# A change to a kernel

A Trainium2 kernel in raw Bass. Each change is traced through the code before it is run; then its result is given, and at the end why.

## The inputs

From the reference program:

~~~python
kernel_name = 'mk_xattn_ffn_d4_seqx_r8_81bec6'
~~~

The reference program's inputs, by name, type and shape:

~~~text
x: float32 [32, 128, 128]
ctx_1024: float32 [32, 128, 128]
fside_Bx16_0: float32 [32, 16]
mask_BxS2_if0: int32 [32, 128]
L0_xattn_w_q: float32 [128, 128]
L0_xattn_b_q: float32 [128]
L0_xattn_w_k: float32 [128, 128]
L0_xattn_b_k: float32 [128]
L0_xattn_w_v: float32 [128, 128]
L0_xattn_b_v: float32 [128]
L0_xattn_w_out: float32 [128, 128]
L0_xattn_b_out: float32 [128]
L0_ffn_w_freq_real: float32 [128, 128]
L0_ffn_w_freq_imag: float32 [128, 128]
L0_ffn_bias: float32 [128]
L1_xattn_Wk: float32 [128, 128]
L1_xattn_bk: float32 [128]
L1_xattn_Wv: float32 [128, 128]
L1_xattn_bv: float32 [128]
L1_xattn_Wq: float32 [128, 128]
L1_xattn_bq: float32 [128]
L1_xattn_Woff: float32 [80, 128]
L1_xattn_boff: float32 [80]
L1_xattn_Wo: float32 [128, 128]
L1_xattn_bo: float32 [128]
L1_ffn_gate_w: float32 [8, 128]
L1_ffn_w_up: float32 [8, 384, 128]
L1_ffn_w_down: float32 [8, 128, 192]
L1_ffn_sg_gate: float32 [192, 128]
L1_ffn_sg_up: float32 [192, 128]
L1_ffn_sg_down: float32 [128, 192]
L2_xattn_ln1_w: float32 [128]
L2_xattn_ln1_b: float32 [128]
L2_xattn_ln2_w: float32 [128]
L2_xattn_ln2_b: float32 [128]
L2_xattn_Wq: float32 [128, 1024]
L2_xattn_Wkv: float32 [128, 2048]
L2_xattn_Wout: float32 [1024, 128]
L2_ffn_router_w: float32 [128, 8]
L2_ffn_router_b: float32 [8]
L2_ffn_w1: float32 [8, 128, 1024]
L2_ffn_w2: float32 [8, 512, 128]
L3_xattn_Wq: float32 [128, 128]
L3_xattn_bq: float32 [128]
L3_xattn_Wk: float32 [128, 128]
L3_xattn_bk: float32 [128]
L3_ffn_gate_w: float32 [64, 128]
L3_ffn_gate_bias: float32 [64]
L3_ffn_Wg: float32 [64, 88, 128]
L3_ffn_Wu: float32 [64, 88, 128]
L3_ffn_Wd: float32 [64, 128, 88]
L3_ffn_Sg: float32 [176, 128]
L3_ffn_Su: float32 [176, 128]
L3_ffn_Sd: float32 [128, 176]
~~~

## The kernel

This version passes the check below. Parts that the changes do not touch are left out, as marked.

~~~python
from contextlib import ExitStack
import numpy as np
import concourse.bass as bass
from concourse import mybir
F32 = mybir.dt.float32
BF16 = mybir.dt.bfloat16
I32 = mybir.dt.int32
U16 = mybir.dt.uint16
U32 = mybir.dt.uint32
ALU = mybir.AluOpType
ACT = mybir.ActivationFunctionType
X = mybir.AxisListType.X
ds = bass.ds
P = 128
B = 32
GB = 4
G = B // GB
GT = GB * P
# ... lines 19 to 23 left out
    def __init__(self, sem, per, earlier=0):
        self.sem, self.per, self.credit = sem, per, per + 1 + earlier
    def at(self, g, n):
        return g * self.per + (self.credit + n)
# ... lines 28 to 45 left out
def more(g, b):
    return not isinstance(g, int) or g * GB + b < B
# ... lines 48 to 62 left out
        at = self.words - self.used - words if self.from_end else self.used
# ... lines 64 to 71 left out
        self.bank = [self.psum[:, i * 512:(i + 1) * 512] for i in range(8)]
# ... lines 73 to 97 left out
def layernorm(core, src, start, dst_natural=None, dst_t=None, t_scale=None, t_bias=None, keep=None):
# ... lines 99 to 109 left out
    st = stat.rearrange("p (b s) -> p b s", s=6)
    def dve(v):
# ... lines 112 to 119 left out
        nc.vector.tensor_tensor(mean, st[:, :, 1], st[:, :, 4], ALU.add).then_inc(chain, 1)
        nc.vector.tensor_tensor(delta, st[:, :, 1], st[:, :, 4], ALU.subtract).then_inc(chain, 1)
        nc.vector.tensor_tensor(dev, st[:, :, 2], st[:, :, 5], ALU.add).then_inc(chain, 1)
# ... lines 123 to 178 left out
def stage_attention0(core, arena, start):
    nc, d, bank = core.nc, core.dram, core.bank
    DH, QUADS = P // H, H // GB
# ... lines 182 to 186 left out
    qT, kT = arena.take(GT), arena.take(GT)
# ... lines 188 to 192 left out
    nmT = [arena.take(P, BF16) for _ in range(2)]
# ... lines 194 to 204 left out
    nat = core.shared_counter("att_nat", GB * QUADS, G)
    mx = core.shared_counter("att_mx", GB * QUADS, G)
# ... lines 207 to 209 left out
    st = core.shared_counter("att_st", GB * QUADS, G)
    ex = core.shared_counter("att_ex", GB * QUADS, G)
# ... lines 212 to 224 left out
    def pool(p):
# ... lines 226 to 230 left out
        def prepare(g, b):
            if not more(g, b):
# ... lines 233 to 237 left out
            p.wait_ge(st.sem, st.at(g, (b - GB + 1) * QUADS))
            half = H // 2
            nc.gpsimd.tensor_tensor(
                qm[b % GB][:, half * P:].rearrange("p (h q) -> p h q", h=half),
                qT[:, b % GB * P:(b % GB + 1) * P].unsqueeze(1).to_broadcast([P, half, P]),
# ... lines 243 to 247 left out
    def dve(v):
        fns["dve"](v)
        v.wait_ge(ones_set, 3)
        def mask_q(g, b):
            v.wait_ge(qkv.sem, qkv.at(g, 3 * b + 1))
            v.wait_ge(st.sem, st.at(g, (b - GB + 1) * QUADS))
            half = H // 2
            nc.vector.tensor_tensor(
                qm[b % GB][:, 0:half * P].rearrange("p (h q) -> p h q", h=half),
                qT[:, b % GB * P:(b % GB + 1) * P].unsqueeze(1).to_broadcast([P, half, P]),
                core.head_mask[:, 0:half].unsqueeze(2).to_broadcast([P, half, P]), ALU.mult) \
                .then_inc(qm_v.sem, 1)
        def row_max(g, b, c):
            n = nm[:, b % 2 * H:b % 2 * H + H]
            for t in range(QUADS):
                v.wait_ge(nat.sem, nat.at(g, b * QUADS + t + 1))
                nc.vector.tensor_reduce(n[:, t * 4:t * 4 + 4], bank[t % 2][:, :].rearrange("p (h k) -> p h k", h=4),
                                        X, ALU.max, negate=True).then_inc(mx.sem, 1)
            v.wait_ge(nmt.sem, nmt.at(g, b - 1))
            v.wait_ge(mx.sem, mx.at(g, (b + 1) * QUADS))
            c.link(nc.vector.tensor_copy(nm2[b % 2][:, 0:H], n))
            nc.vector.tensor_tensor(nm2[b % 2][:, H:2 * H], n, nm2[b % 2][:, 0:H], ALU.subtract) \
                .then_inc(nms.sem, 1)
        def normalise(g, b, c):
            v.wait_ge(av.sem, av.at(g, (b + 1) * QUADS))
            o = bank[4 + b % 2][:, 0:H * (DH + 1)].rearrange("p (h e) -> p h e", h=H)
            r = rsum[:, b % 2 * H:b % 2 * H + H]
            c.link(nc.vector.reciprocal(r, o[:, :, DH]))
            v.wait_ge(aot.sem, aot.at(g, b - 1))
            nc.vector.tensor_tensor(ao[:, b % 2 * P:(b % 2 + 1) * P].rearrange("p (h e) -> p h e", h=H),
                                    o[:, :, 0:DH], r.unsqueeze(2).to_broadcast([P, H, DH]), ALU.mult) \
                .then_inc(aon.sem, 1)
# ... lines 280 to 283 left out
        def step(g, b, c):
            if more(g, b + 1):
                row_max(g, b + 1, c)
            if more(g, b + 2):
# ... lines 288 to 290 left out
            normalise(g, b, c)
# ... lines 292 to 294 left out
        row_max(0, 0, c)
# ... lines 296 to 298 left out
    def pe(t):
# ... lines 300 to 302 left out
        def natural(g, b, quads=range(QUADS)):
            t.wait_ge(qm_v.sem, qm_v.at(g, b + 1))
            t.wait_ge(qm_p.sem, qm_p.at(g, b + 1))
            if 0 in quads:
                t.wait_ge(qkv.sem, qkv.at(g, 3 * b + 3))
            for q in quads:
                t.wait_ge(mx.sem, mx.at(g, b * QUADS + q - 1))
                for i in range(4):
                    h = q * 4 + i
                    ins = nc.tensor.matmul(bank[q % 2][:, i * P:(i + 1) * P], qm[b % GB][:, h * P:(h + 1) * P],
                                           kT[:, b % GB * P:(b % GB + 1) * P], start=True, stop=True)
                ins.then_inc(nat.sem, 1)
        def turn_max(g, b):
            t.wait_ge(nms.sem, nms.at(g, b + 1))
            t.wait_ge(nmc.sem, nmc.at(g, b))
            if more(g, b + 1):
                t.wait_ge(qkv.sem, qkv.at(g, 3 * (b + 2)))
            nc.tensor.transpose(bank[7][:, 0:P // 2].bitcast(BF16), nm2[b % 2], core.ident_b).then_inc(nmt.sem, 1)
        def attend(g, b):
            def av_quad(q):
                n = b * QUADS + q
                t.wait_ge(ex.sem, ex.at(g, n + 1))
                if q == 0:
                    t.wait_ge(aon.sem, aon.at(g, b - 1))
                for i in range(4):
                    h = q * 4 + i
                    ins = nc.tensor.matmul(bank[4 + b % 2][:, h * (DH + 1):(h + 1) * (DH + 1)],
                                           pT[q % 2][:, i * P:(i + 1) * P], vaug[:, b % GB, h, :], start=True, stop=True)
                ins.then_inc(av.sem, 1)
            t.wait_ge(nmc.sem, nmc.at(g, b + 1))
            for q in range(QUADS):
                n = b * QUADS + q
                t.wait_ge(ex.sem, ex.at(g, n - 1))
                nc.tensor.matmul(bank[2 + q % 2][:, :], kT[:, b % GB * P:(b % GB + 1) * P],
                                 qm[b % GB][:, q * 4 * P:(q * 4 + 4) * P], start=True, stop=False)
                for i in range(4):
                    h = q * 4 + i
                    ins = nc.tensor.matmul(bank[2 + q % 2][:, i * P:(i + 1) * P], core.sel_head[:, h * P:(h + 1) * P],
                                           nmT[b % 2], start=False, stop=i == 3)
                ins.then_inc(st.sem, 1)
                if more(g, b + 1):
                    natural(g, b + 1, [q])
                if q:
                    av_quad(q - 1)
                if b and q == 1:
                    turn_out(g, b - 1)
                if b and q == 3:
                    project_out(g, b - 1)
            av_quad(QUADS - 1)
        def turn_out(g, b):
            t.wait_ge(aon.sem, aon.at(g, b + 1))
            t.wait_ge(xd.sem, xd.at(g, b))
            nc.tensor.transpose(bank[6][:, 0:P], ao[:, b % 2 * P:(b % 2 + 1) * P], core.ident).then_inc(aot.sem, 1)
        def project_out(g, b):
            t.wait_ge(aoc.sem, aoc.at(g, b + 1))
            nc.tensor.matmul(bank[6][:, P:2 * P], aoT[:, b % 2 * P:(b % 2 + 1) * P], wo, start=True, stop=False)
            nc.tensor.matmul(bank[6][:, P:2 * P], core.ones_row, core.bias["a0_out"], start=False, stop=True) \
                .then_inc(yd.sem, 1)
        def project(g, b):
            t.wait_ge(nmc.sem, nmc.at(g, b - 1))
            t.wait_ge(qkv.sem, qkv.at(g, 3 * b))
            at = ds((g * GB + b) * P, P)
            nc.tensor.matmul(bank[7][:, P:2 * P], wq, xnT[:, at], start=True, stop=True)
            nc.tensor.matmul(bank[7][:, 2 * P:3 * P], wk, ctxT[:, at], start=True, stop=True)
            t.wait_ge(ct.sem, ct.at(g, b + 1))
            nc.tensor.matmul(bank[7][:, 3 * P:4 * P], cT[:, b % GB * P:(b % GB + 1) * P], wv, start=True, stop=False)
            nc.tensor.matmul(bank[7][:, 3 * P:4 * P], core.ones_row, core.bias["a0_v"], start=False, stop=True) \
                .then_inc(proj.sem, 1)
        def step(g, b):
            if more(g, b + 2):
                project(g, b + 2)
            attend(g, b)
            if more(g, b + 1):
                turn_max(g, b + 1)
        project(0, 0)
        project(0, 1)
        natural(0, 0)
# ... lines 380 to 382 left out
        turn_out(G - 1, GB - 1)
        project_out(G - 1, GB - 1)
    def act(a):
# ... lines 386 to 388 left out
        def copy_max(g, b):
            a.wait_ge(nmt.sem, nmt.at(g, b + 1))
            a.wait_ge(st.sem, st.at(g, (b - 1) * QUADS))
            nc.scalar.activation(nmT[b % 2], bank[7][:, 0:P // 2].bitcast(BF16), ACT.Copy).then_inc(nmc.sem, 1)
        def exps(g, b):
            for q in range(QUADS):
                n = b * QUADS + q
                a.wait_ge(st.sem, st.at(g, n + 1))
                a.wait_ge(av.sem, av.at(g, n - 1))
                nc.scalar.activation(pT[q % 2], bank[2 + q % 2][:, :], ACT.Exp, scale=SCALE).then_inc(ex.sem, 1)
                if b and q == 1:
                    copy_ao(g, b - 1)
        def copy_ao(g, b):
            a.wait_ge(aot.sem, aot.at(g, b + 1))
            a.wait_ge(yd.sem, yd.at(g, b - 1))
            nc.scalar.activation(aoT[:, b % 2 * P:(b % 2 + 1) * P], bank[6][:, 0:P], ACT.Copy).then_inc(aoc.sem, 1)
        def copy_qkv(g, b):
            if not more(g, b):
# ... lines 407 to 411 left out
            nc.scalar.activation(qT[:, slot], bank[7][:, P:2 * P], ACT.Identity, bias=bqk[:, 0:1]).then_inc(qkv.sem, 1)
            nc.scalar.activation(kT[:, slot], bank[7][:, 2 * P:3 * P], ACT.Identity, bias=bqk[:, 1:2]) \
# ... lines 414 to 416 left out
        def step(g, b):
            copy_qkv(g, b + 2)
            exps(g, b)
            if more(g, b + 1):
# ... lines 421 to 426 left out
        copy_ao(G - 1, GB - 1)
    return dict(load=load, pool=pool, dve=dve, pe=pe, act=act), [(xd.sem, xd.at(G, 0))]
def stage_fourier_ffn(core, arena, start):
    nc, d, bank = core.nc, core.dram, core.bank
# ... lines 431 to 486 left out
def stage_attention1(core, arena, start):
    nc, d, bank = core.nc, core.dram, core.bank
# ... lines 489 to 492 left out
    QUADS, CH = R // 4, 4
# ... lines 494 to 560 left out
        for sem, n in start:
# ... lines 562 to 592 left out
    def pe(t):
# ... lines 594 to 644 left out
        def project_out(g, b):
            t.wait_ge(cxc.sem, cxc.at(g, b + 1))
            nc.tensor.matmul(bank[7][:, P:2 * P], cxT, wo, start=True, stop=False)
            nc.tensor.matmul(bank[7][:, P:2 * P], core.ones_row, core.bias["a1_out"], start=False, stop=True) \
                .then_inc(yd.sem, 1)
        with t.Fori(0, G) as g:
# ... lines 651 to 671 left out
            for s in range(GB + 2):
                if s < GB:
                    for m in range(QUADS):
# ... lines 675 to 678 left out
                        if m == 2 and s >= 2:
                            project_out(g, s - 2)
# ... lines 681 to 685 left out
                elif s - 2 >= 0:
                    project_out(g, s - 2)
# ... lines 688 to 867 left out
def stage_attention2(core, arena, start):
    nc, d, bank = core.nc, core.dram, core.bank
    x, xnT = core.x, core.xnT
    DH = 64
    TILES = H * DH // P
    QUADS = H // 4
# ... lines 874 to 880 left out
    qT, kT = arena.take(TILES * GT), arena.take(TILES * GT)
# ... lines 882 to 885 left out
    nmT = [arena.take(P, BF16) for _ in range(2)]
# ... lines 887 to 889 left out
    def head(q, i):
        return q // 2 * 8 + 2 * i + q % 2
    def rows_of(buf, h, b):
        part, b = slice(h % 2 * DH, h % 2 * DH + DH), b % GB
        return buf[part, h // 2 * GT + b * P:h // 2 * GT + (b + 1) * P]
    w_in, ctx_in, set_, gain_set = (core.sem(f"a2_{n}") for n in ("w_in", "ctx_in", "set", "gain_set"))
    ln_ctx, ctx_done = layernorm(core, nat_buf, [(ctx_in, 16), (w_in, 48)] + start, dst_t=cnT,
                                 t_scale=lnp[:, 0:1], t_bias=lnp[:, 1:2])
    ln_x, x_done = layernorm(core, x, [ctx_done], dst_natural=nat_buf)
    ln_xx, xx_done = layernorm(core, nat_buf, [x_done], dst_t=xnT, t_scale=lnp[:, 2:3], t_bias=lnp[:, 3:4])
    pj = core.shared_counter("att_pj", 6 * GB, G)
    qd = core.shared_counter("att_qd", 2 * GB, G)
    kvc = core.shared_counter("att_kvc", 4 * GB, G)
    ct = core.shared_counter("att_ct", GB, G)
    nat = core.shared_counter("att_nat", GB * QUADS, G)
    mx = core.shared_counter("att_mx", GB * QUADS, G)
    nms = core.shared_counter("att_nms", GB, G)
    nmt = core.shared_counter("att_nmt", GB, G)
    nmc = core.shared_counter("att_nmc", GB, G)
    st = core.shared_counter("att_st", GB * QUADS, G)
    ex = core.shared_counter("att_ex", GB * QUADS, G)
    av = core.shared_counter("att_av", GB * QUADS, G)
    aon = core.shared_counter("att_aon", GB * QUADS, G)
    aot = core.shared_counter("att_aot", GB * 2, G)
    aoc = core.shared_counter("att_aoc", GB * 2, G)
    yd = core.shared_counter("att_yd", GB, G)
    xd = core.shared_counter("att_xd", GB, G)
    chain = core.shared_counter("att_chain", GB * (1 + QUADS), G)
    def load(s):
        s.dma_start(w, d["a2_w"]).then_inc(w_in, 16)
        s.dma_start(lnp, d["a2_ln"]).then_inc(w_in, 16)
        s.dma_start(shift, d["a2_shift"]).then_inc(w_in, 16)
        s.dma_start(nat_buf, d["ctx"]).then_inc(ctx_in, 16)
    def pool(p):
        for sem, n in start:
            p.wait_ge(sem, n)
        nc.gpsimd.memset(vaug[:, :, :, DH:E1], 1.0).then_inc(set_, 1)
        for t in nm2:
            nc.gpsimd.memset(t, 0.0).then_inc(set_, 1)
        for f in (ln_ctx, ln_x, ln_xx):
            f["pool"](p)
        p.wait_ge(*ctx_done)
        with p.Fori(0, G) as g:
            for b in range(GB):
                p.wait_ge(pj.sem, pj.at(g, 6 * (b - GB + 1)))
                nc.gpsimd.tensor_copy(cT[:, b * P:(b + 1) * P], cnT[:, ds((g * GB + b) * P, P)]).then_inc(ct.sem, 1)
    def dve(v):
        for f in (ln_ctx, ln_x, ln_xx):
            f["dve"](v)
        v.wait_ge(set_, 3)
        nc.vector.tensor_scalar(gain, shift, 1.0, None, ALU.add).then_inc(gain_set, 1)
        v.wait_ge(gain_set, 1)
        def scale_q(g, b, half):
            v.wait_ge(pj.sem, pj.at(g, 6 * b + half + 1))
            for i in range(4):
                t = half * 4 + i
                col = (g * GB + b) * TILES + t
                at = t * GT + b % GB * P
                ins = nc.vector.tensor_scalar(qT[:, at:at + P], bank[6][:, i * P:(i + 1) * P], gain[:, ds(col, 1)],
                                              shift[:, ds(col, 1)], ALU.mult, ALU.add)
            ins.then_inc(qd.sem, 1)
        def row_max(g, b, q):
            n = nm[:, b % 2 * H:b % 2 * H + H]
            v.wait_ge(nat.sem, nat.at(g, b * QUADS + q + 1))
            nc.vector.tensor_reduce(n[:, q * 4:q * 4 + 4], bank[q % 2].rearrange("p (h k) -> p h k", h=4),
                                    X, ALU.max, negate=True).then_inc(mx.sem, 1)
        def split_max(g, b, c):
            n = nm[:, b % 2 * H:b % 2 * H + H]
            v.wait_ge(nmt.sem, nmt.at(g, b - 1))
            v.wait_ge(mx.sem, mx.at(g, (b + 1) * QUADS))
            c.link(nc.vector.tensor_copy(nm2[b % 2][:, 0:H], n))
            nc.vector.tensor_tensor(nm2[b % 2][:, H:2 * H], n, nm2[b % 2][:, 0:H], ALU.subtract) \
                .then_inc(nms.sem, 1)
        def normalise(g, b, q, c):
            n = b * QUADS + q
            v.wait_ge(av.sem, av.at(g, n + 1))
            o = bank[4 + q % 2][:, 0:4 * E1].rearrange("p (h e) -> p h e", h=4)
            r = rsum[:, q % 2 * 4:q % 2 * 4 + 4]
            c.link(nc.vector.reciprocal(r, o[:, :, DH]))
            if q == 0:
                v.wait_ge(aot.sem, aot.at(g, 2 * (b - 1)))
            out = ao[b % 2].rearrange("p (o i s e) -> p o i s e", o=2, i=4, s=2)[:, q // 2, :, q % 2, :]
            nc.vector.tensor_tensor(out, o[:, :, 0:DH], r.unsqueeze(2).to_broadcast([P, 4, DH]), ALU.mult) \
                .then_inc(aon.sem, 1)
        def update(g, b):
            v.wait_ge(yd.sem, yd.at(g, b + 1))
# ... lines 976 to 993 stand in the diff
                scale_q(0, b, half)
        for q in range(QUADS):
            row_max(0, 0, q)
        split_max(0, 0, c)
        step(0, 0, c)
        run_sequences(v, step, chain, c.n)
        update(G - 1, GB - 1)
    def pe(t):
# ... lines 1002 to 1016 stand in the diff
            t.wait_ge(xd.sem, xd.at(g, b - 1))
            nc.tensor.transpose(bank[7][:, 0:P // 2].bitcast(BF16), nm2[b % 2], core.ident_b).then_inc(nmt.sem, 1)
        def project(g, b, k):
            if k == 0:
                t.wait_ge(aoc.sem, aoc.at(g, 2 * (b - 3)))
                t.wait_ge(kvc.sem, kvc.at(g, 4 * b))
            elif k < 3:
                t.wait_ge(qd.sem, qd.at(g, 2 * b + k))
            else:
                t.wait_ge(kvc.sem, kvc.at(g, 4 * b + k - 2))
            if k < 4:
                src, wt = (xnT, wq) if k < 2 else (cnT, wk)
                for i in range(4):
                    tile = k % 2 * 4 + i
                    ins = nc.tensor.matmul(bank[6][:, i * P:(i + 1) * P], wt[:, tile * P:(tile + 1) * P],
                                           src[:, ds((g * GB + b) * P, P)], start=True, stop=True)
            else:
                t.wait_ge(ct.sem, ct.at(g, b + 1))
                ins = nc.tensor.matmul(bank[6], cT[:, b % GB * P:(b % GB + 1) * P], wv[:, k % 2 * GT:(k % 2 + 1) * GT],
                                       start=True, stop=True)
            ins.then_inc(pj.sem, 1)
        def turn_out(g, b, half):
            if half == 0:
                t.wait_ge(aon.sem, aon.at(g, (b + 1) * QUADS))
                t.wait_ge(kvc.sem, kvc.at(g, 4 * (b + 4)) if more(g, b + 3) else kvc.at(G, 0))
            t.wait_ge(aoc.sem, aoc.at(g, 2 * b + half))
            for i in range(4):
                k = half * 4 + i
                ins = nc.tensor.transpose(bank[6][:, i * P:(i + 1) * P], ao[b % 2][:, k * P:(k + 1) * P], core.ident)
            ins.then_inc(aot.sem, 1)
        def project_out(g, b):
            t.wait_ge(aoc.sem, aoc.at(g, 2 * b + 2))
            t.wait_ge(nmc.sem, nmc.at(g, b + 2) if more(g, b + 1) else nmc.at(G, 0))
            t.wait_ge(xd.sem, xd.at(g, b))
            for k in range(TILES):
                ins = nc.tensor.matmul(bank[7][:, 2 * P:3 * P], aoT[:, k * P:(k + 1) * P], wo[:, k * P:(k + 1) * P],
                                       start=k == 0, stop=k == TILES - 1)
            ins.then_inc(yd.sem, 1)
        def av_quad(g, b, q):
            n = b * QUADS + q
            t.wait_ge(ex.sem, ex.at(g, n + 1))
            t.wait_ge(aon.sem, aon.at(g, n - 1))
            for i in range(4):
                ins = nc.tensor.matmul(bank[4 + q % 2][:, i * E1:(i + 1) * E1], pT[q % 2][:, i * P:(i + 1) * P],
                                       vaug[:, b % GB, head(q, i), :], start=True, stop=True)
# ... lines 1062 to 1100 stand in the diff
        turn_out(G - 1, GB - 1, 0)
        turn_out(G - 1, GB - 1, 1)
        project_out(G - 1, GB - 1)
    def act(a):
        for f in (ln_ctx, ln_xx):
            f["act"](a)
        a.wait_ge(set_, 3)
        def copy_max(g, b):
            a.wait_ge(nmt.sem, nmt.at(g, b + 1))
            a.wait_ge(st.sem, st.at(g, (b - 1) * QUADS))
            nc.scalar.activation(nmT[b % 2], bank[7][:, 0:P // 2].bitcast(BF16), ACT.Copy).then_inc(nmc.sem, 1)
        def copy_k(g, b, half):
            a.wait_ge(pj.sem, pj.at(g, 6 * b + half + 3))
            out = kT.rearrange("p (t b k) -> p t b k", b=GB, k=P)[:, half * 4:half * 4 + 4, b % GB, :]
            nc.scalar.activation(out, bank[6].rearrange("p (t k) -> p t k", k=P), ACT.Copy).then_inc(kvc.sem, 1)
        def copy_v(g, b, half):
            a.wait_ge(pj.sem, pj.at(g, 6 * b + half + 5))
            nc.scalar.activation(vaug[:, b % GB, half * H // 2:(half + 1) * H // 2, 0:DH],
                                 bank[6].rearrange("p (h e) -> p h e", e=DH), ACT.Copy).then_inc(kvc.sem, 1)
        def copy_ao(g, b, half):
            a.wait_ge(aot.sem, aot.at(g, 2 * b + half + 1))
            a.wait_ge(yd.sem, yd.at(g, b))
            nc.scalar.activation(aoT[:, half * GT:(half + 1) * GT], bank[6], ACT.Copy).then_inc(aoc.sem, 1)
        def step(g, b):
            for q in range(QUADS):
                n = b * QUADS + q
# ... lines 1127 to 1139 stand in the diff
            for f in (copy_k, copy_v):
                for half in range(2):
                    f(0, b, half)
        copy_max(0, 0)
        step(0, 0)
        run_sequences(a, step)
        copy_ao(G - 1, GB - 1, 0)
        copy_ao(G - 1, GB - 1, 1)
    return dict(load=load, pool=pool, dve=dve, pe=pe, act=act), [(xd.sem, xd.at(G, 0))]
def stage_attention3(core, arena, start):
    nc, d, bank = core.nc, core.dram, core.bank
    x, xnT, ctxT = core.x, core.xnT, core.ctxT
    C1 = P + 1
    w, bqk = arena.take(2 * P), arena.take(2)
    ctxa = arena.take(B * C1)
    qT, kT, pT = arena.take(GT), arena.take(GT), arena.take(GT)
    nm, rsum = arena.take(GB), arena.take(GB)
    nm2, nmT = arena.take(GB * P, BF16), arena.take(GB * P, BF16)
    fns, ln_done = layernorm(core, x, start, dst_t=xnT)
    w_in, set_ = core.sem("a3_w_in"), core.sem("a3_set")
    pj = core.shared_counter("att_pj", 2, G)
    pc = core.shared_counter("att_pc", 2, G)
    nat = core.shared_counter("att_nat", 1, G)
    nms = core.shared_counter("att_nms", 1, G)
    nmt = core.shared_counter("att_nmt", 1, G)
    nmc = core.shared_counter("att_nmc", 1, G)
    st = core.shared_counter("att_st", 1, G)
    ex = core.shared_counter("att_ex", 1, G)
    av = core.shared_counter("att_av", 2, G)
    xd = core.shared_counter("att_xd", 2, G)
    chain = core.shared_counter("att_chain", 4, G)
    def load(s):
        s.dma_start(w, d["a3_w"]).then_inc(w_in, 16)
        s.dma_start(bqk, d["a3_bqk"]).then_inc(w_in, 16)
        s.dma_start(ctxa.rearrange("p (b e) -> p b e", e=C1)[:, :, 0:P], d["ctx"].rearrange("p (b d) -> p b d", d=P)) \
            .then_inc(w_in, 16)
    def pool(p):
        for sem, n in start:
            p.wait_ge(sem, n)
        nc.gpsimd.memset(ctxa.rearrange("p (b e) -> p b e", e=C1)[:, :, P:C1], 1.0).then_inc(set_, 1)
        nc.gpsimd.memset(nm2, 0.0).then_inc(set_, 1)
        fns["pool"](p)
    def pe(t):
        fns["pe"](t)
        t.wait_ge(w_in, 48)
        t.wait_ge(set_, 2)
        t.wait_ge(*ln_done)
        with t.Fori(0, G) as g:
            t.wait_ge(pc.sem, pc.at(g, 0))
            nc.tensor.matmul(bank[0], w[:, 0:P], xnT[:, ds(g * GT, GT)], start=True, stop=True).then_inc(pj.sem, 1)
            nc.tensor.matmul(bank[1], w[:, P:2 * P], ctxT[:, ds(g * GT, GT)], start=True, stop=True) \
                .then_inc(pj.sem, 1)
            t.wait_ge(pc.sem, pc.at(g, 2))
            t.wait_ge(nms.sem, nms.at(g, 0))
            for b in range(GB):
                cols = slice(b * P, (b + 1) * P)
                ins = nc.tensor.matmul(bank[2][:, cols], qT[:, cols], kT[:, cols], start=True, stop=True)
            ins.then_inc(nat.sem, 1)
            t.wait_ge(nms.sem, nms.at(g, 1))
            for b in range(GB):
                cols = slice(b * P, (b + 1) * P)
                ins = nc.tensor.transpose(bank[3].bitcast(BF16)[:, cols], nm2[:, cols], core.ident_b)
            ins.then_inc(nmt.sem, 1)
            t.wait_ge(nmc.sem, nmc.at(g, 1))
            for b in range(GB):
                cols = slice(b * P, (b + 1) * P)
                nc.tensor.matmul(bank[4][:, cols], kT[:, cols], qT[:, cols], start=True, stop=False)
                ins = nc.tensor.matmul(bank[4][:, cols], core.sel_head[:, 0:P], nmT[:, cols], start=False, stop=True)
            ins.then_inc(st.sem, 1)
            t.wait_ge(ex.sem, ex.at(g, 1))
            for pair in range(2):
                t.wait_ge(xd.sem, xd.at(g, pair - 1))
                for i in range(2):
                    b = pair * 2 + i
                    ins = nc.tensor.matmul(bank[5 + pair][:, i * C1:(i + 1) * C1], pT[:, b * P:(b + 1) * P],
                                           ctxa[:, ds((g * GB + b) * C1, C1)], start=True, stop=True)
                ins.then_inc(av.sem, 1)
    def act(a):
        fns["act"](a)
        a.wait_ge(w_in, 48)
        with a.Fori(0, G) as g:
            a.wait_ge(st.sem, st.at(g, 0))
            for i, dst in enumerate((qT, kT)):
# ... lines 1223 to 1225 left out
            nc.scalar.activation(nmT, bank[3].bitcast(BF16)[:, 0:GT], ACT.Copy).then_inc(nmc.sem, 1)
            a.wait_ge(st.sem, st.at(g, 1))
            a.wait_ge(av.sem, av.at(g, 0))
            nc.scalar.activation(pT, bank[4], ACT.Exp).then_inc(ex.sem, 1)
    def dve(v):
# ... lines 1231 to 1233 left out
        with v.Fori(0, G) as g:
            c = Chain(v, chain, g)
            v.wait_ge(nat.sem, nat.at(g, 1))
# ... lines 1237 to 1252 left out
        self.core, self.e, self.steps = core, experts, steps
# ... lines 1254 to 1385 left out
def stage_experts(tag, make_router, experts, top_k, shared, width, rows, quads, router_bias=None):
    TILES = -(-(B * P * top_k + experts * (P - 1)) // P)
    TILES = -(-TILES // (4 * quads)) * 4 * quads
# ... lines 1389 to 1394 left out
    def stage(core, arena, start):
        nc, d, bank = core.nc, core.dram, core.bank
# ... lines 1397 to 1405 left out
        natural = arena.take(B * P)
# ... lines 1407 to 1425 left out
        fns, ln_done = layernorm(core, x, start, dst_t=xnT, keep=natural)
# ... lines 1427 to 1472 left out
        gathered = [natural[:, i * K2 * P:(i + 1) * K2 * P] for i in range(2)]
        before = scratch[:, 0:B * experts]
# ... lines 1475 to 1490 left out
        def sp(s):
            def places_to(g, i, sig):
                s.dma_start(index[i], place[:, ds((2 * g + i) * K2, K2)]).then_inc(sig[i].sem, 16)
            def stage_rows(g, i):
                places_to(g, i, xl)
                s.dma_start(staged[i], natural[:, ds((2 * g + i) * 2 * P, 2 * P)]).then_inc(xl[i].sem, 16)
# ... lines 1497 to 1839 left out
def build(nc, d, out, last_stage):
    with ExitStack() as ctx:
        core = Core(nc, ctx, d)
        core.x = core.sb("x", B * P)
        core.ctxT = core.sb("ctxT", B * P)
        core.xnT = core.sb("xnT", B * P)
        core.ln_stat, core.ln_moments = core.sb("ln_stat", 6 * B)[:, :], core.sb("ln_moments", 4 * B)
        core.ln_rstd, core.ln_xn = core.sb("ln_rstd", B)[:, :], core.sb("ln_xn", GT)
        consts = core.sb("consts", sum(CONSTS.values()))
        at = 0
# ... lines 1850 to 1852 left out
        core.held = core.sem("held")
        core.ident, core.ones_row = core.const["ident"], core.const["ones_row"]
        core.head_mask, core.neg_half = core.const["head_mask"], core.const["neg_half"]
        bias = core.sb("bias_rows", sum(BIAS_ROWS.values()))
        core.bias, at = {}, 0
# ... lines 1858 to 1861 left out
        core.bias_all, core.bf16_all = bias[:, :], cb[:, :]
        core.ident_b, core.sel_head = cb[:, 0:P], cb[:, P:P + H * P]
        core.earlier_b, core.ones_b = cb[:, P + H * P:2 * P + H * P], cb[:, 2 * P + H * P:3 * P + H * P]
        core.sorted_x = nc.dram_tensor("sorted_x", (SORTED_TILES * P, P), F32, kind="Internal").ap()
# ... lines 1866 to 1881 left out
        def _(s):
# ... lines 1883 to 1891 left out
            for i, st in enumerate(stages):
# ... lines 1893 to 1896 left out
                if "sp" in st:
                    st["sp"](s)
# ... lines 1899 to 1903 left out
        def _(t):
            for st in stages:
                st["pe"](t)
        @block.scalar
        def _(a):
            for st in stages:
                st["act"](a)
        @block.vector
        def _(v):
            for st in stages:
                st["dve"](v)
        @block.gpsimd
        def _(p):
            nc.gpsimd.memset(zeros, 0.0).then_inc(zeroed, 1)
            for st in stages:
                st["pool"](p)
# ... lines 1920 to 2016 left out
~~~

## The check

Each version is built for the chip and then run in the instruction-level simulator with its race detector on. The run must end, and the outputs must be finite and agree with the reference within bounds. A version can fail by a data race, a semaphore race, a deadlock, NaN or inf, wrong values, a read of memory that it has not written, or a refusal by the build. The simulator fills memory that was never written with NaN and refuses most reads of bytes that still belong to an earlier tile. The race detector takes semaphore waits and drains, with what follows from them, as order. Queue order serves between TensorE's matmuls and transposes, except in the row-tile case below; on another engine it does not order a compute instruction's write after an earlier compute instruction's read, whatever the distance. It also counts as data races, when nothing orders them, two engines on one PSUM bank and 32-partition quadrant, reads included; two matmuls from different row tiles of one tiling mode into one bank and quadrant; and two Pool instructions in which different Q7 cores both read or both write the same 16 partitions, the cores being counted from each operand's start partition. A wait on an engine's compute instruction covers its earlier compute instructions. Most reads of SBUF or PSUM bytes last written under another tensor's name are refused, padding included.

## Change 1, to the kernel above

~~~diff
--- before.py
+++ after.py
@@ -976,18 +976,21 @@
             xs = x[:, ds((g * GB + b) * P, P)]
             nc.vector.tensor_tensor(xs, xs, bank[7][:, 2 * P:3 * P], ALU.add).then_inc(xd.sem, 1)
         def step(g, b, c):
-            for q in range(QUADS):
-                if more(g, b + 2) and q < 2:
-                    scale_q(g, b + 2, q)
+            for p in range(2):
+                if more(g, b + 2):
+                    scale_q(g, b + 2, p)
                 if more(g, b + 1):
-                    row_max(g, b + 1, q)
-                if more(g, b + 1) and q == 3:
+                    row_max(g, b + 1, 2 * p)
+                    row_max(g, b + 1, 2 * p + 1)
+                if more(g, b + 1) and p == 1:
                     split_max(g, b + 1, c)
-                if q:
-                    normalise(g, b, q - 1, c)
+                if p == 0:
+                    normalise(g, b, 0, c)
+                    normalise(g, b, 1, c)
+            normalise(g, b, 2, c)
             if b:
                 update(g, b - 1)
-            normalise(g, b, QUADS - 1, c)
+            normalise(g, b, 3, c)
         c = Chain(v, chain, 0)
         for b in range(2):
             for half in range(2):
@@ -1002,15 +1005,30 @@
         for f in (ln_ctx, ln_xx):
             f["pe"](t)
         t.wait_ge(*xx_done)
-        def natural(g, b, q):
-            if q == 0:
+        def natural_pair(g, b, p):
+            if p == 0:
                 t.wait_ge(kvc.sem, kvc.at(g, 4 * b + 4))
-            t.wait_ge(mx.sem, mx.at(g, b * QUADS + q - 1))
+            t.wait_ge(mx.sem, mx.at(g, b * QUADS + 2 * p))
             for i in range(4):
-                h = head(q, i)
-                ins = nc.tensor.matmul(bank[q % 2][:, i * P:(i + 1) * P], rows_of(qT, h, b), rows_of(kT, h, b),
-                                       start=True, stop=True)
-            ins.then_inc(nat.sem, 1)
+                for s in range(2):
+                    h = head(2 * p + s, i)
+                    ins = nc.tensor.matmul(bank[s][:, i * P:(i + 1) * P], rows_of(qT, h, b), rows_of(kT, h, b),
+                                           start=True, stop=True)
+                    if i == 3:
+                        ins.then_inc(nat.sem, 1)
+        def scores_pair(g, b, p):
+            t.wait_ge(ex.sem, ex.at(g, b * QUADS + 2 * p))
+            for i in range(4):
+                for s in range(2):
+                    h = head(2 * p + s, i)
+                    nc.tensor.matmul(bank[2 + s][:, i * P:(i + 1) * P], rows_of(kT, h, b), rows_of(qT, h, b),
+                                     start=i == 0, stop=False, skip_group_check=True)
+            for s in range(2):
+                for i in range(4):
+                    k = (2 * p + s) * 4 + i
+                    ins = nc.tensor.matmul(bank[2 + s][:, i * P:(i + 1) * P], core.sel_head[:, k * P:(k + 1) * P],
+                                           nmT[b % 2], start=False, stop=i == 3, skip_group_check=True)
+                ins.then_inc(st.sem, 1)
         def turn_max(g, b):
             t.wait_ge(nms.sem, nms.at(g, b + 1))
             t.wait_ge(nmc.sem, nmc.at(g, b))
@@ -1062,39 +1080,38 @@
             ins.then_inc(av.sem, 1)
         def step(g, b):
             t.wait_ge(nmc.sem, nmc.at(g, b + 1))
-            for q in range(QUADS):
-                n = b * QUADS + q
-                t.wait_ge(ex.sem, ex.at(g, n - 1))
-                for i in range(4):
-                    h = head(q, i)
-                    out = bank[2 + q % 2][:, i * P:(i + 1) * P]
-                    nc.tensor.matmul(out, rows_of(kT, h, b), rows_of(qT, h, b), start=True, stop=False)
-                    k = q * 4 + i
-                    ins = nc.tensor.matmul(out, core.sel_head[:, k * P:(k + 1) * P], nmT[b % 2],
-                                           start=False, stop=True)
-                ins.then_inc(st.sem, 1)
-                if more(g, b + 2) and q < 3:
-                    project(g, b + 2, 2 * q)
-                if b and q == 3:
-                    turn_out(g, b - 1, 0)
-                if more(g, b + 1):
-                    natural(g, b + 1, q)
-                if more(g, b + 2) and q < 3:
-                    project(g, b + 2, 2 * q + 1)
-                if b and q == 3:
-                    turn_out(g, b - 1, 1)
-                if q:
-                    av_quad(g, b, q - 1)
-                if b and q == 3:
-                    project_out(g, b - 1)
-            av_quad(g, b, QUADS - 1)
+            scores_pair(g, b, 0)
+            if more(g, b + 2):
+                project(g, b + 2, 0)
+            if more(g, b + 1):
+                natural_pair(g, b + 1, 0)
+            if more(g, b + 2):
+                project(g, b + 2, 1)
+                project(g, b + 2, 2)
+            av_quad(g, b, 0)
+            av_quad(g, b, 1)
+            scores_pair(g, b, 1)
+            if more(g, b + 2):
+                project(g, b + 2, 3)
+            if more(g, b + 1):
+                natural_pair(g, b + 1, 1)
+            if more(g, b + 2):
+                project(g, b + 2, 4)
+                project(g, b + 2, 5)
+            av_quad(g, b, 2)
+            if b:
+                turn_out(g, b - 1, 0)
+            av_quad(g, b, 3)
+            if b:
+                turn_out(g, b - 1, 1)
+                project_out(g, b - 1)
             if more(g, b + 1):
                 turn_max(g, b + 1)
         for b in range(2):
             for k in range(6):
                 project(0, b, k)
-        for q in range(QUADS):
-            natural(0, 0, q)
+        for p in range(2):
+            natural_pair(0, 0, p)
         turn_max(0, 0)
         step(0, 0)
         run_sequences(t, step)
@@ -1127,13 +1144,15 @@
                 a.wait_ge(st.sem, st.at(g, n + 1))
                 a.wait_ge(av.sem, av.at(g, n - 1))
                 nc.scalar.activation(pT[q % 2], bank[2 + q % 2], ACT.Exp, scale=SCALE).then_inc(ex.sem, 1)
-                for half in range(2):
-                    if q == 1 and more(g, b + 2):
-                        copy_k(g, b + 2, half)
-                    if q == 2 and more(g, b + 2):
-                        copy_v(g, b + 2, half)
-                    if q == 3 and b:
-                        copy_ao(g, b - 1, half)
+                if more(g, b + 2) and q == 1:
+                    copy_k(g, b + 2, 0)
+                if more(g, b + 2) and q == 3:
+                    copy_k(g, b + 2, 1)
+                    copy_v(g, b + 2, 0)
+                    copy_v(g, b + 2, 1)
+            if b:
+                copy_ao(g, b - 1, 0)
+                copy_ao(g, b - 1, 1)
             if more(g, b + 1):
                 copy_max(g, b + 1)
         for b in range(2):
~~~

### Trace

1. The diff, hunk by hunk.
 - Hunk 1, VectorE `step`: the four-trip loop becomes two trips of `p`. Touches `scale_q` (bank 6 to qT, `qd`), `row_max` (banks 0/1, `mx`), `split_max` (`nms`), `normalise` (banks 4/5, `aon`) and `update` (bank 7, `xd`).
 - Hunk 2, TensorE: `natural` becomes `natural_pair`, two quads interleaved over banks 0 and 1 (`nat`, wait on `mx`). New `scores_pair` writes banks 2 and 3 (`st`, wait on `ex`), with `start=i == 0` and `skip_group_check`.
 - Hunk 3, TensorE `step`: new order of scores, `project` (bank 6, `pj`), naturals, `av_quad` (banks 4/5, `av`), `turn_out` and `project_out`; the prologue uses `natural_pair`.
 - Hunk 4, ScalarE `step`: `copy_k`, `copy_v` (`kvc`) and `copy_ao` (`aoc`) move to other trips.

2. Row tiles in `natural_pair`. `head(q, i)` is `q // 2 * 8 + 2 * i + q % 2`. For p=0, s=0 gives heads 0, 2, 4, 6 and s=1 gives 1, 3, 5, 7. `rows_of` uses partitions 0-63 for even heads and 64-127 for odd heads. Do two row tiles write one bank? `bank[s]` keeps s=0 in bank 0 and s=1 in bank 1, for both p, so the two row tiles never share a bank here. The increments sit on the i=3 matmuls, s=0 first. The Trainium skill states that matmuls start and complete in program order, so `nat` n+1 covers bank 0's quad.

3. Reuse of banks 0 and 1. `t.wait_ge(mx.sem, mx.at(g, b * QUADS + 2 * p))`: for b=1, p=0 this needs 4 maxes, all of batch 0; for p=1 it needs 6, which includes batch 1's quads 0 and 1. VectorE issues `row_max(1, 0)` and `row_max(1, 1)` consecutively before anything belonging to p=1. That closes the reuse of these banks.

4. Accumulation in `scores_pair`. Bank 2, p=0: i=0 has `start=True`, which clears the bits of the whole 2 KiB bank over all four quadrants and sets columns 0-127. i=1..3 have `start=False` on columns 128-511, where the bits are clear, so they overwrite. The Trainium skill's PSUM page gives exactly this idiom for groups in disjoint columns of one bank. The four `sel_head` matmuls then find set bits and add. Bank 3 is the same with the other row tile. No second start intervenes in banks 2 or 3, so the sums are sound. The `ex` wait at 4b + 2p means that both earlier exps have read these banks.

5. Operands. The score matmuls take 64 partitions of kT and qT on both sides at the same start and give 128 output columns; the `sel_head` matmuls use all 128 partitions. These are the old operands in a new order. Batch b's qT was waited for through `project`'s `qd` waits, and its kT through `kvc.at(g, 4 * b + 4)` in `natural_pair`.

6. First TensorE step, g=0, b=0. The prologue has projected batches 0 and 1, and VectorE has run `scale_q` for both, so `qd` stands at 4 relative to its credit. TensorE then issues:
 - `scores_pair(g, b, 0)`: `nmc` 1 and `ex` 0, both satisfied.
 - `project(0, 2, 0)`: `kvc` 8, which the ScalarE prologue gives with 2 batches × 4 copies; `pj` becomes 13.
 - `natural_pair(0, 1, 0)`: `kvc` 8 and `mx` 4, given by the prologue's `row_max` calls; `nat` becomes 6.
 - `project(0, 2, 1)`: waits `qd.at(g, 2 * b + k)` = 5.
 - `project(0, 2, 2)`: waits `qd` = 6.
 - Only after that, `av_quad(g, b, 0)`, which raises `av` to 1.

7. VectorE in the same step. p=0: `scale_q(0, 2, 0)` waits `pj` 13, present, and raises `qd` to 5. `row_max(0, 1, 0)` and `row_max(0, 1, 1)` wait `nat` 5 and 6, present. Then `normalise(g, b, 0, c)` runs `v.wait_ge(av.sem, av.at(g, n + 1))` with n=0, that is `av` 1. The trip p=1, with `scale_q(g, b + 2, p)`, follows in program order.

8. Can `qd` reach 6 otherwise? The stage's printed code increments `qd` in one place, `ins.then_inc(qd.sem, 1)` in `scale_q`, once per half. The prologue's two batches give 4 and `scale_q(0, 2, 0)` gives 5. The sixth increment belongs to `scale_q(0, 2, 1)`, which lies behind `normalise(0, 0, 0)` and `normalise(0, 0, 1)` on VectorE. The credit in `at` is the same for every n of the counter, so it cannot supply a missing increment.

9. Can `av` reach 1 otherwise? `av` rises only at the end of `av_quad`, and the first one of this stage stands behind `project(0, 2, 2)` on TensorE. The cycle is therefore: TensorE waits at `project(0, 2, 2)` for `qd` 6; VectorE owes that but waits in `normalise(0, 0, 0)` for `av` 1; TensorE owes that behind its wait. Each engine's stream is taken in order, and a semaphore wait blocks what follows it. Could ScalarE break the cycle? It increments neither semaphore. After exp 1 it stops in `copy_k(0, 2, 0)` at `pj` 15, which is `project(0, 2, 2)` itself.

10. Comparison with the removed order. There q=1 ran `scale_q(g, b + 2, 1)` before `normalise(g, b, 0, c)`, while TensorE issued `project(..., 2)` before `av_quad(g, b, 0)`. The half-1 scaling then needed no `av`, so no cycle existed. The new VectorE order moves both normalises ahead of it; the new TensorE order keeps `av_quad` behind project 2.

11. Remaining places. The later ScalarE order is consistent: project 3 needs `copy_k` half 0, issued after exp 1; project 4 needs half 1, issued after exp 3, which needs `st` 4b+4 and `av` 4b+2, both already issued by then. `turn_out(b-1, 0)` asks `kvc` 4(b+3), all of batch b+2's copies, which precede it. `turn_out(b-1, 1)` asks `copy_ao` half 0, after the exps. `update(b-1)` asks `project_out(b-1)`, which needs `normalise` 1 through `av_quad` 3's `aon` wait, and that precedes it. These close, but are reached only past the stall.

12. Weighing. Banks 0-3 are ordered by `mx`, `nat`, `ex` and `st`, and no race is found before the stall. The cycle of steps 6 to 9 holds on every schedule, at the first step of the stage with batch 2 ahead. The forecast is that the run stops with TensorE, VectorE and ScalarE waiting for ever.

Verdict before the run: it deadlocks (chance of passing: 3 in 100).

### Result

The version deadlocked.

~~~text
DeadlockException: Deadlock detected!
simulate(): machine quiescent with 23 timeline(s) still parked — deadlock:
  Core 0: PE waits for DVE, DVE waits for PE.
  The program has branches, so an instruction said to be still to come may never run.
  Core 0: PE is stuck at I-4458 (Matmult, kernel.py:1049): att_qd (Sem217) is 134 and must be >= 135. DVE I-13592 (TensorScalarPtr, kernel.py:948) would add 1, but comes 8 instructions after I-13580, where DVE is stuck; 10 more instructions would add to it.
  Core 0: DVE is stuck at I-13580 (Reciprocal, kernel.py:968): att_av (Sem127) is 257 and must be >= 258. PE I-4467 (Matmult, kernel.py:1078) would add 1, but comes 8 instructions after I-4458, where PE is stuck; 33 more instructions would add to it.
  Core 0: PL is stuck at I-18149 (FusedRegOps, just before kernel.py:935): att_pj (Sem216) is 143 and must be >= 147. PE I-4461
~~~

## Trying a fix

Step 9 found this cycle: TensorE's `att_qd` 134 against 135 is `project(0, 2, 2)` lacking the sixth scaling, and VectorE's `att_av` 257 against 258 is `normalise(0, 0, 0)` lacking `av_quad(0, 0, 0)`. The half-1 `scale_q` must precede both normalises.

~~~diff
--- before.py
+++ after.py
@@ -978,6 +978,6 @@
         def step(g, b, c):
             for p in range(2):
-                if more(g, b + 2):
-                    scale_q(g, b + 2, p)
+                if more(g, b + 2) and p == 0:
+                    scale_q(g, b + 2, 0)
                 if more(g, b + 1):
                     row_max(g, b + 1, 2 * p)
@@ -986,4 +986,6 @@
                     split_max(g, b + 1, c)
                 if p == 0:
+                    if more(g, b + 2):
+                        scale_q(g, b + 2, 1)
                     normalise(g, b, 0, c)
                     normalise(g, b, 1, c)
~~~

The moved scaling waits for `project(b+2, 1)`, which TensorE issues after naturals whose maxes need only earlier batches, so `qd` rises before any `av` is needed. Increment counts and chain links stay equal. The later waits on `kvc`, `aon`, `aoc`, `yd` and `xd` also close when followed through a step. The remaining risk is a fault in the paired scores or in the left-out `run_sequences` that the stall hid. Chance of passing: 88 in 100.

The patched version passed the check.

The run confirms that the moved scaling breaks the cycle and that the stall hid no second fault in the simulator; the patched version was not run on a chip. The patch cures the fault, adds no wait and gives up only the `scale_q` of trip p=1. The cause's "must precede both normalises" holds only while TensorE keeps project 2 ahead of `av_quad`; by the printed waits, project 2 behind both quads would also close.

## Why change 1 failed

The rule is the code's own waits taken with each engine's program order: an increment must not stand behind a wait that needs, through another engine, what that increment releases. Before the change, VectorE's trip q=1 ran the second `scale_q` ahead of its first `normalise`. The Trainium skill's hang page names an unsatisfiable set of semaphore waits as a cause of hangs, so a chip would hang too (not run).

The trace in hindsight. The forecast was right. Steps 6 to 9 decided it, and they hold.

Step 8 leaned on the printed lines for the counter's credit, since the body of `shared_counter` is left out; the one-short values settle that doubt. Step 9's ScalarE stop at `pj` 15 agrees with `att_pj` at 143, if `att_pj`'s base is 129 (likely), but the printed message does not show ScalarE. The pass of the patched version supports the bank and accumulation reasoning of steps 2 to 4 and the later waits of step 11 for the simulator; no chip run exists.

To carry over. When a change reorders work on two engines at once, list for each wait the increment that meets it and what stands ahead of that increment on its own engine; here, moving `normalise` ahead of the second `scale_q` closed a cycle with `project` ahead of `av_quad`.
